# A change to a kernel

A Trainium2 kernel in raw Bass. Each change is traced through the code before it is run; then its result is given, and at the end why.

## The inputs

From the reference program:

~~~python
kernel_name = 'mk_xattn_ffn_d1_seqx_r4_1de65c'
~~~

The reference program's inputs, by name, type and shape:

~~~text
x: float32 [32, 128, 1024]
ctx_4096: float32 [32, 128, 1024]
L0_xattn_Wq: float32 [512, 128]
L0_xattn_Wk: float32 [512, 128]
L0_xattn_Wv: float32 [512, 128]
L0_xattn_Wo: float32 [128, 512]
L0_xattn_bo: float32 [128]
L0_xattn_g: float32 [1, 128, 1]
L0_ffn_weight_q4: int32 [16384, 32]
L0_ffn_weight_scale: float32 [16384, 1]
L0_ffn_bias: float32 [1024]
~~~

## The kernel

This version passes the check below. Parts that the changes do not touch are left out, as marked.

~~~python
from contextlib import ExitStack
import math
import concourse.bass as bass
from concourse import mybir
F32 = mybir.dt.float32
F32R = mybir.dt.float32r
I32 = mybir.dt.int32
ALU = mybir.AluOpType
ACT = mybir.ActivationFunctionType
AX_X = mybir.AxisListType.X
B, C, N = 32, 128, 1024
HEADS, DH = 8, 64
HID = HEADS * DH
P = 128
NC = N // P
JC = HID // P
HALF = N // 2
OUT, GROUP = 1024, 64
NG = N // GROUP
LN_EPS = 1e-5
NORM_MIN = 1e-12
SLOTS = NC
# ... lines 23 to 33 stand in the diff
W_ITERATIONS = (0, 1)
def t_delay(what, n):
    return {"qT": 0 if n < 6 else -1, "ss": -1, "kT": 1, "cT": 1, "xT": -2, "wT": 0}[what]
def t_jobs(t):
    jobs = []
    for i, slot in enumerate(T_ORDER):
        here = list(slot)
        if t in W_ITERATIONS:
            here.append(("wT", i))
        jobs += [(w, n) for w, n in here
                 if t is None or w == "wT" or 0 <= t + t_delay(w, n) < B]
    return jobs
def build(nc, x, ctx_in, wq, wk, wv, wo, bo, g, w_q4, w_scale, f_bias, out):
    x_d = x.rearrange("b c n -> (b c) n")
    c_d = ctx_in.rearrange("b c n -> (b c) n")
    out_d = out.rearrange("b c n -> (b c) n")
    q4_d = w_q4.rearrange("(a p g) j -> a p (g j)", p=P, g=NG)
    scale_d = w_scale.rearrange("(a p g) o -> p a (g o)", p=P, g=NG)
    with ExitStack() as stack:
# ... lines 53 to 71 left out
        cx = sb("cx", [P, N])
        c_hi, c_lo = sb("c_hi", [P, N], F32R), sb("c_lo", [P, N], F32R)
        cT = sb("cT", [P, NC, P])
        ek = sb("ek", [P, N])
        kT = sb("kT", [P, NC, HID])
# ... lines 77 to 80 left out
        m_s = scratch[:, 0:HID]
        a_n = scratch[:, HID:2 * HID].rearrange("p (j o) -> p j o", j=JC)
        r0 = scratch
        a_hi, a_lo = sb("a_hi", [P, JC, P], F32R), sb("a_lo", [P, JC, P], F32R)
# ... lines 85 to 87 left out
        nrm = sb("nrm", [P, N])
        xr = sb("xr", [P, N])
        x1b = sb("x1b", [P, N])
        xT_hi, xT_lo = sb("xT_hi", [P, NC, P], F32R), sb("xT_lo", [P, NC, P], F32R)
        q_max, q_rz = sb("q_max", [P, 2, HEADS]), sb("q_rz", [P, 4, HEADS])
        k_nmax, k_sum = sb("k_nmax", [P, JC]), sb("k_sum", [P, JC])
        k_sum8, k_rz = sb("k_sum8", [P, JC]), sb("k_rz", [P, JC])
        st1, mv1, ve1, rs1 = sb("st1", [P, 12]), sb("mv1", [P, 2]), sb("ve1", [P, 1]), sb("rs1", [P, 1])
        st2, mv2, ve2, rs2 = sb("st2", [P, 12]), sb("mv2", [P, 2]), sb("ve2", [P, 1]), sb("rs2", [P, 1])
        raw = kT
# ... lines 98 to 107 left out
        ob = psum("ob", [P, 512])
        x_loaded, ctx_loaded, res_loaded, stored = sem("x_loaded"), sem("ctx_loaded"), sem("res_loaded"), sem("stored")
# ... lines 110 to 113 left out
        q_logits, k_logits, m_ready, a_ready = sem("q_logits"), sem("k_logits"), sem("m_ready"), sem("a_ready")
        out_ready, y_ready = sem("out_ready"), sem("y_ready")
        turned = {w: sem(f"{w}_turned") for w in PER}
        taken = {w: sem(f"{w}_taken") for w in PER}
        q_exp, k_exp, qT_hi_done, xn_hi_done, c_hi_done = sem("q_exp"), sem("k_exp"), sem("qT_hi_done"), sem("xn_hi_done"), sem("c_hi_done")
        m_copied, a_hi_done, sq_done, sq_hi_done, o1_done = sem("m_copied"), sem("a_hi_done"), sem("sq_done"), sem("sq_hi_done"), sem("o1_done")
        norm_done, ln_done, r0_done, xT_hi_done = sem("norm_done"), sem("ln_done"), sem("r0_done"), sem("xT_hi_done")
        q_max_done, q_sub, q_sum_done, q_rz_done, k_max_done = sem("q_max_done"), sem("q_sub"), sem("q_sum_done"), sem("q_rz_done"), sem("k_max_done")
        k_sum8_done, k_rz_done, a_scaled, st1_done, mv1_done = sem("k_sum8_done"), sem("k_rz_done"), sem("a_scaled"), sem("st1_done"), sem("mv1_done")
        xn_done, clamped, r_done, o_scaled = sem("xn_done"), sem("clamped"), sem("r_done"), sem("o_scaled")
        st2_done, mv2_done, xn1_done, result = sem("st2_done"), sem("mv2_done"), sem("xn1_done"), sem("result")
        st_seen = sem("st_seen")
        q_scaled, xn_lo_done, c_lo_done, a_lo_done, sq_lo_done = sem("q_scaled"), sem("xn_lo_done"), sem("c_lo_done"), sem("a_lo_done"), sem("sq_lo_done")
        ve1_done, rs1_done, ve2_done, rs2_done, newton, x1_done, x1b_done = (
            sem("ve1_done"), sem("rs1_done"), sem("ve2_done"), sem("rs2_done"), sem("newton"), sem("x1_done"), sem("x1b_done"))
        def wait(eng, semaphore, per, t, delay, n):
            if isinstance(t, int) and t + delay >= B:
                return
            until(eng, semaphore, t * per + (delay * per + n))
# ... lines 133 to 135 left out
        def live(t, delay):
            return not isinstance(t, int) or 0 <= t + delay < B
# ... lines 138 to 150 left out
        def _(sp):
# ... lines 152 to 162 left out
            def iteration(t):
# ... lines 164 to 170 left out
                if live(t, -1):
                    until(sp, x1b_done, x1_used)
                    until(sp, xn1_done, x1_used)
                    sp.dma_start(xr[:], x_d[bass.ds(row[-1], P), :]).then_inc(res_loaded, 16)
                if live(t, 2):
                    until(sp, turned["cT"], c_turned)
                    sp.dma_start(cx[:], c_d[bass.ds(row[2], P), :]).then_inc(ctx_loaded, 16)
# ... lines 178 to 188 left out
        def _(pe):
            pe.wait_ge(ident_set, 1)
            pe.wait_ge(raw_loaded, 64)
            for which, bank in ((0, ql[0]), (1, ql[1]), (3, ob)):
# ... lines 193 to 196 left out
            for h in range(HEADS):
                r = slice(DH * (h % 2), DH * (h % 2) + DH)
                j = slice((h // 2) * P, (h // 2 + 1) * P)
                at = HALF * (h % 2) + P * (h // 2)
                mm = pe.matmul(kl[:, at:at + P], raw[r, 2, j], raw[r, 4, j], start=True, stop=True)
# ... lines 202 to 204 left out
            def iteration(t):
# ... lines 206 to 213 left out
                def bank_for(what, n):
                    at = line.index((0, what, n))
                    if at >= 2:
                        back, w, m = line[at - 2]
                        if w == "wT":
                            pe.wait_ge(taken[w], SLOTS * (t + back) + m + 1)
                        else:
                            wait(pe, taken[w], PER[w], t, back + t_delay(w, m), m + 1)
                    return tb[at % 2]
                def turn_q(i, delay):
                    wait(pe, q_scaled, 8, t, delay, i + 1)
                    bank = bank_for("qT", i)
                    for j in range(JC):
                        mm = pe.transpose(bank[:, j * P:(j + 1) * P], qs[:, i % 4, j * P:(j + 1) * P], ident[:])
                    mm.then_inc(turned["qT"], 1)
                def turn_k(j):
                    wait(pe, k_exp, 4, t, 1, j + 1)
                    for half in range(2):
                        bank = bank_for("kT", 2 * j + half)
                        for c in range(4):
# ... lines 234 to 241 stand in the diff
                            mm = pe.transpose(bank[:, c * P:(c + 1) * P], src[:, n * P:(n + 1) * P], ident[:])
                        mm.then_inc(turned[what], 1)
                def k_logit(j):
                    if j == 0:
                        wait(pe, c_lo_done, 1, t, 1, 1)
                        wait(pe, a_scaled, 2, t, 0, 2)
                    wait(pe, k_exp, 4, t, 1, j)
                    w = slice(j * P, (j + 1) * P)
                    for half in range(2):
                        m = slice(half * HALF, (half + 1) * HALF)
                        mm = three_passes(pe, kl[:, m], wkT_hi[:, w], wkT_lo[:, w], c_hi[:, m], c_lo[:, m], True, True)
                    mm.then_inc(k_logits, 1)
                def ffn(p):
                    half = p // 4
                    if p == 0:
                        wait(pe, taken["xT"], 2, t, -2, 2)
                        wait(pe, result, 2, t, -3, 2)
                        if isinstance(t, int) and t == 2:
                            pe.wait_ge(taken["wT"], 16)
                    if p == 4:
                        wait(pe, result, 2, t, -2, 1)
                    o = slice(half * HALF, (half + 1) * HALF)
                    for c in (2 * (p % 4), 2 * (p % 4) + 1):
                        mm = three_passes(pe, yb[:], xT_hi[:, c, :], xT_lo[:, c, :],
                                          wT_hi[:, c, o], wT_lo[:, c, o], c == 0, c == NC - 1)
                    if p % 4 == 3:
                        mm.then_inc(y_ready, 1)
                def m_part(p):
                    if p == 0:
                        wait(pe, taken["kT"], 8, t, 0, 8)
                        wait(pe, taken["cT"], 2, t, 0, 2)
                        wait(pe, o1_done, 2, t, -1, 1)
                    for c in (2 * p, 2 * p + 1):
                        mm = pe.matmul(ob[:], cT[:, c, :], kT[:, c, :], start=(c == 0), stop=(c == NC - 1))
                    if p == 3:
                        mm.then_inc(m_ready, 1)
                def a_part():
                    wait(pe, m_copied, 1, t, 0, 1)
                    wait(pe, k_exp, 4, t, 0, 4)
                    for j in range(JC):
                        mm = pe.matmul(kl[:, j * 2 * P:(j + 1) * 2 * P], m_s[:, j * P:(j + 1) * P],
                                       pT[:, j * 2 * P:(j + 1) * 2 * P], start=True, stop=True)
                    mm.then_inc(a_ready, 1)
                def out_half(half, delay):
                    if half == 0:
                        wait(pe, taken["qT"], 8, t, delay, 4)
                        wait(pe, a_lo_done, 1, t, delay, 1)
                        wait(pe, o1_done, 2, t, -1, 2)
                    else:
                        wait(pe, taken["qT"], 8, t, delay, 8)
                        wait(pe, m_copied, 1, t, 0, 1)
                    for j in range(JC):
                        mm = three_passes(pe, ob[:], a_hi[:, j, :], a_lo[:, j, :],
                                          qT_hi[:, half, j, :], qT_lo[:, half, j, :], j == 0, j == JC - 1)
                    mm.then_inc(out_ready, 1)
                def squares(half):
                    wait(pe, sq_lo_done, 2, t, -1, half + 1)
                    bank = bank_for("ss", half)
                    pe.matmul(bank[:], ones_r[:], sq_hi[:], start=True, stop=False)
                    pe.matmul(bank[:], ones_r[:], sq_lo[:], start=False, stop=True).then_inc(turned["ss"], 1)
                def q_logit(i, delay):
                    if i % 4 == 0:
                        wait(pe, xn_lo_done, 2, t, delay, 1 + i // 4)
                    wait(pe, q_sub, 8, t, delay, i - 1)
                    r = slice(i * P, (i + 1) * P)
                    three_passes(pe, ql[i % 2][:], xn_hi[:, r], xn_lo[:, r], wqT_hi[:], wqT_lo[:],
                                 True, True).then_inc(q_logits, 1)
                q, q_old, keys, tail, feed = live(t, 0), live(t, -1), live(t, 1), live(t, -1), live(t, -2)
# ... lines 310 to 317 stand in the diff
                        turn_q(i - 2, 0)
                    if i < 7 and q:
                        q_logit(i + 1, 0)
# ... lines 321 to 344 stand in the diff
                        if feed:
                            ffn(3)
                        if keys:
# ... lines 348 to 367 stand in the diff
                        for c in range(4):
                            mm = pe.transpose(bank[:, c * P:(c + 1) * P], w_f[:, c * P:(c + 1) * P], ident[:])
                        mm.then_inc(turned["wT"], 1)
            pipeline(pe, iteration, -1)
        def bank_of(t, what, n):
            if isinstance(t, int):
                at = sum(len(t_jobs(s)) for s in range(-1, t)) + t_jobs(t).index((what, n))
            else:
                at = sum(len(t_jobs(s)) for s in range(-1, 3)) + t_jobs(None).index((what, n))
            return tb[at % 2]
        @block.scalar
        def _(act):
            nc.scalar.preload_act_table_set("natural_log_exp_and_others")
            act.wait_ge(raw_turned, 1)
            nc.scalar.copy(wqT_hi[:], ql[0][:]).then_inc(whi_set, 1)
            act.wait_ge(raw_turned, 2)
            nc.scalar.copy(wkT_hi[:], ql[1][:]).then_inc(whi_set, 1)
            act.wait_ge(raw_turned, 3)
            nc.scalar.copy(raw[:, 4, :], ob[:]).then_inc(woT_copied, 1)
            act.wait_ge(p_ready, 1)
            nc.scalar.copy(pT[:].rearrange("p (j a o) -> p a j o", j=JC, a=2),
                           kl[:].rearrange("p (a j o) -> p a j o", j=JC, a=2)).then_inc(p_copied, 1)
            act.wait_ge(smalls_set, 3)
            def iteration(t):
                q, q_old, keys, tail, feed = live(t, 0), live(t, -1), live(t, 1), live(t, -1), live(t, -2)
                def split_q(i, delay):
                    wait(act, turned["qT"], 8, t, delay, i + 1)
                    if i % 4 == 0:
                        wait(act, out_ready, 2, t, delay - 1, i // 4 + 1)
                    nc.scalar.copy(qT_hi[:, i // 4, :, (i % 4) * P:(i % 4 + 1) * P],
                                   bank_of(t, "qT", i)[:].rearrange("p (j n) -> p j n", j=JC)).then_inc(qT_hi_done, 1)
                def q_exponent(i):
                    wait(act, q_sub, 8, t, 0, i + 1)
                    nc.scalar.activation(qs[:, i % 4, :], qs[:, i % 4, :], ACT.Exp).then_inc(q_exp, 1)
                def k_exponent(j):
                    wait(act, k_max_done, 4, t, 1, j + 1)
                    wait(act, turned["kT"], 8, t, 1, 2 * j)
                    if j == 0:
                        wait(act, k_sum8_done, 1, t, 0, 1)
                    nc.scalar.activation(ek[:], kl[:], ACT.Exp, bias=k_nmax[:, j:j + 1],
                                         accum_out=k_sum[:, j:j + 1]).then_inc(k_exp, 1)
                def copy_k(j):
                    for half in range(2):
                        wait(act, turned["kT"], 8, t, 1, 2 * j + half + 1)
                        if j == 0 and half == 0:
                            wait(act, m_ready, 1, t, 0, 1)
# ... lines 414 to 427 stand in the diff
                    wait(act, turned["ss"], 2, t, -1, half + 1)
                    if half == 0:
                        wait(act, turned["xT"], 2, t, -2, 2)
                    nc.scalar.copy(nrm[:, half * HALF:(half + 1) * HALF],
                                   bank_of(t, "ss", half)[:]).then_inc(taken["ss"], 1)
                def split_xn(half, delay):
                    h = slice(half * HALF, (half + 1) * HALF)
# ... lines 435 to 492 stand in the diff
                            if half == 0:
                                wait(act, y_ready, 2, t, -3, 2)
# ... lines 495 to 500 stand in the diff
                        a, wh = u // 2, u % 2
                        nc.scalar.copy(wT_hi[:, 4 * wh:4 * wh + 4, a * P:(a + 1) * P],
                                       bank_of(t, "wT", i)[:].rearrange("p (c k) -> p c k", c=4)).then_inc(wT_hi_done, 1)
                    if isinstance(t, int) and 0 <= SLOTS * t + i + 1 < 2 * OUT // P:
                        u = SLOTS * t + i + 1
                        until(act, w_bits, 2 * u)
                        act.dma_start(q4_i, q4_d[u // 2, :, 256 * (u % 2):256 * (u % 2) + 256]).then_inc(q4_loaded, 16)
            pipeline(act, iteration, -1)
        @block.vector
        def _(dve):
            nc.vector.memset(ones_f, 1.0).then_inc(ones_set, 1)
            nc.vector.memset(pow_half[:], -0.5).then_inc(ones_set, 1)
            nc.vector.memset(eps_c[:], LN_EPS).then_inc(ones_set, 1)
            dve.wait_ge(ones_set, 3)
            nc.vector.tensor_copy(ones_r[:], ones_f).then_inc(smalls_set, 1)
            dve.wait_ge(small_loaded, 64)
            nc.vector.tensor_scalar(g_neg[:], g_c[:], -math.sqrt(C), None, ALU.mult).then_inc(s_gneg, 1)
            nc.vector.tensor_scalar(w_s2, w_s, 2.0 / 15.0, None, ALU.mult).then_inc(smalls_set, 1)
            dve.wait_ge(s_gneg, 1)
            nc.vector.tensor_tensor(bg_neg[:], bo_c[:], g_neg[:], ALU.mult).then_inc(smalls_set, 1)
            dve.wait_ge(whi_set, 1)
            nc.vector.tensor_tensor(wqT_lo[:], ql[0][:], wqT_hi[:], ALU.subtract).then_inc(raw_copied, 1)
            dve.wait_ge(whi_set, 2)
            nc.vector.tensor_tensor(wkT_lo[:], ql[1][:], wkT_hi[:], ALU.subtract).then_inc(raw_copied, 1)
# ... lines 525 to 527 left out
            def iteration(t):
                q, q_old, keys, tail, feed = live(t, 0), live(t, -1), live(t, 1), live(t, -1), live(t, -2)
# ... lines 530 to 532 left out
                def q_subtract(i):
                    wait(dve, q_max_done, 8, t, 0, i + 1)
                    wait(dve, turned["qT"], 8, t, 0, i - 3)
                    nc.vector.tensor_tensor(heads(qs[:, i % 4, :]), heads(ql[i % 2][:]),
                                            q_max[:, i % 2, :].unsqueeze(2).to_broadcast([P, HEADS, DH]),
                                            ALU.subtract).then_inc(q_sub, 1)
                def q_total(i, delay):
                    wait(dve, q_exp, 8, t, delay, i + 1)
                    nc.vector.tensor_reduce(q_rz[:, i % 4, :], heads(qs[:, i % 4, :]), AX_X, ALU.add).then_inc(q_sum_done, 1)
                def q_reciprocal(i, delay):
                    wait(dve, q_sum_done, 8, t, delay, i + 1)
                    nc.vector.reciprocal(q_rz[:, i % 4, :], q_rz[:, i % 4, :]).then_inc(q_rz_done, 1)
                def lo_q(i, delay):
                    at = (slice(None), i // 4, slice(None), slice((i % 4) * P, (i % 4 + 1) * P))
                    wait(dve, qT_hi_done, 8, t, delay, i + 1)
                    nc.vector.tensor_tensor(qT_lo[at], bank_of(t, "qT", i)[:].rearrange("p (j n) -> p j n", j=JC),
                                            qT_hi[at], ALU.subtract).then_inc(taken["qT"], 1)
                def k_maximum(j):
                    wait(dve, k_logits, 4, t, 1, j + 1)
                    nc.vector.tensor_reduce(k_nmax[:, j:j + 1], kl[:], AX_X, ALU.max, negate=True).then_inc(k_max_done, 1)
                def normalise_x(half, delay):
                    h = slice(half * HALF, (half + 1) * HALF)
                    wait(dve, rs1_done, 1, t, delay, 1)
                    nc.vector.tensor_scalar(xa[:, h], xa[:, h], mv1[:, 0:1], rs1[:], ALU.subtract, ALU.mult
                                            ).then_inc(xn_done, 1)
                def finish(half):
                    h = slice(half * HALF, (half + 1) * HALF)
                    wait(dve, y_ready, 2, t, -2, half + 1)
                    if half == 0:
                        wait(dve, x1b_done, 1, t, -2, 1)
                    nc.vector.tensor_tensor(x1b[:, h], yb[:], x1b[:, h], ALU.add).then_inc(result, 1)
                for i in range(SLOTS):
                    if isinstance(t, int) and t in W_ITERATIONS:
                        u = SLOTS * t + i
                        a, wh = u // 2, u % 2
                        pairs = w_i.rearrange("p (n two) -> p n two", two=2)
                        dve.wait_ge(q4_loaded, 16 * (u + 1))
                        wait(dve, turned["wT"], 1, u, 0, 0)
                        nc.vector.tensor_scalar(pairs[:, :, 0], q4_i, 15, None, ALU.bitwise_and).then_inc(w_bits, 1)
                        nc.vector.tensor_scalar(pairs[:, :, 1], q4_i, 4, 15, ALU.logical_shift_right,
                                                ALU.bitwise_and).then_inc(w_bits, 1)
                    if i == 0 and q_old:
                        q_total(7, -1)
                    if i > 0 and q:
# ... lines 577 to 605 stand in the diff
                        for head in range(2):
                            r = slice(DH * head, DH * (head + 1))
# ... lines 608 to 638 stand in the diff
                            nc.vector.bn_stats(st2[:, 6 * half:6 * half + 6], xr[:, half * HALF:(half + 1) * HALF]).then_inc(st2_done, 1)
# ... lines 640 to 657 stand in the diff
                        nc.vector.tensor_tensor(wT_lo[at], bank_of(t, "wT", i)[:].rearrange("p (c k) -> p c k", c=4),
                                                wT_hi[at], ALU.subtract).then_inc(taken["wT"], 1)
            pipeline(dve, iteration, -1)
        @block.gpsimd
        def _(pool):
            pool.wait_ge(ones_set, 3)
            nc.gpsimd.affine_select(out=ident[:], in_=ones_f, compare_op=ALU.is_equal, fill=0.0, base=0,
                                    pattern=[[-1, P]], channel_multiplier=1).then_inc(ident_set, 1)
            pool.wait_ge(small_loaded, 64)
            def iteration(t):
                q, q_old, keys, tail, feed = live(t, 0), live(t, -1), live(t, 1), live(t, -1), live(t, -2)
                def scale_q(i, delay):
                    wait(pool, q_rz_done, 8, t, delay, i + 1)
                    v = qs[:, i % 4, :].rearrange("p (h d) -> p h d", h=HEADS)
                    nc.gpsimd.tensor_tensor(v, v, q_rz[:, i % 4, :].unsqueeze(2).to_broadcast([P, HEADS, DH]),
                                            ALU.mult).then_inc(q_scaled, 1)
                def lo_xn(half, delay):
# ... lines 675 to 682 stand in the diff
                    nc.gpsimd.tensor_tensor(ve[:], mv[:, 1:2], eps_c[:], ALU.add).then_inc(ve_done, 1)
# ... lines 684 to 703 stand in the diff
                        nc.gpsimd.tensor_tensor(x1b[:], xr[:], bias_bc[:], ALU.add).then_inc(x1b_done, 1)
                    if i == 2 and keys:
                        deviation(1, mv1_done, mv1, ve1_done, ve1, rs1_done, rs1)
# ... lines 707 to 721 stand in the diff
                        pool.wait_ge(w_scaled, u + 1)
                        v = w_f.rearrange("p (g e) -> p g e", e=GROUP)
                        nc.gpsimd.tensor_tensor(v, v, w_s[:, a, 8 * wh:8 * wh + 8].unsqueeze(2).to_broadcast([P, 8, GROUP]),
                                                ALU.subtract).then_inc(w_ready, 1)
            pipeline(pool, iteration, -1)
_INS = ["x", "ctx_4096", "L0_xattn_Wq", "L0_xattn_Wk", "L0_xattn_Wv", "L0_xattn_Wo", "L0_xattn_bo", "L0_xattn_g",
        "L0_ffn_weight_q4", "L0_ffn_weight_scale", "L0_ffn_bias"]
def kernel(**inputs):
    import numpy as _np
    import concourse.bacc as _bacc
    from concourse import mybir as _mybir
    from concourse.bass_utils import run_bass_kernel_spmd as _run
    nc = _bacc.Bacc("TRN2", target_bir_lowering=False, num_devices=1)
    arrays, args = {}, []
    for name in _INS:
# ... lines 737 to 743 left out
~~~

## The check

Each version is built for the chip and then run in the instruction-level simulator with its race detector on. The run must end, and the outputs must be finite and agree with the reference within bounds. A version can fail by a data race, a semaphore race, a deadlock, NaN or inf, wrong values, a read of memory that it has not written, or a refusal by the build. The simulator fills memory that was never written with NaN and refuses most reads of bytes that still belong to an earlier tile.

## Change 1, to the kernel above

~~~diff
--- before.py
+++ after.py
@@ -23,11 +23,11 @@
 T_ORDER = [
     [("qT", 6), ("xT", 0), ("xT", 1)],
     [("ss", 0), ("qT", 7)],
-    [("qT", 0)],
+    [("qT", 0), ("ss", 1)],
     [("qT", 1)],
-    [("ss", 1), ("qT", 2), ("kT", 0), ("kT", 1)],
-    [("qT", 3), ("cT", 0), ("cT", 1), ("kT", 2), ("kT", 3)],
-    [("qT", 4), ("kT", 4), ("kT", 5)],
+    [("qT", 2), ("kT", 0), ("kT", 1)],
+    [("qT", 3), ("cT", 0), ("kT", 2), ("kT", 3)],
+    [("qT", 4), ("cT", 1), ("kT", 4), ("kT", 5)],
     [("qT", 5), ("kT", 6), ("kT", 7)],
 ]
 PER = {"qT": 8, "ss": 2, "kT": 8, "cT": 2, "xT": 2, "wT": 8}
@@ -234,8 +234,8 @@
                             n = 4 * half + c
                             mm = pe.transpose(bank[:, c * P:(c + 1) * P], ek[:, n * P:(n + 1) * P], ident[:])
                         mm.then_inc(turned["kT"], 1)
-                def turn_rows(what, src):
-                    for half in range(2):
+                def turn_rows(what, src, halves):
+                    for half in halves:
                         bank = bank_for(what, half)
                         for c in range(4):
                             n = 4 * half + c
@@ -310,8 +310,6 @@
                 for i in range(SLOTS):
                     if i == 1 and tail:
                         squares(0)
-                    if i == 4 and tail:
-                        squares(1)
                     if i < 2 and q_old:
                         turn_q(i + 6, -1)
                     if i >= 2 and q:
@@ -321,24 +319,26 @@
                     if i == 7 and keys:
                         q_logit(0, 1)
                     if i == 0:
+                        if feed:
+                            wait(pe, xn1_done, 1, t, -2, 1)
+                            turn_rows("xT", nrm, (0, 1))
                         if q:
                             m_part(0)
                             m_part(1)
-                        if feed:
-                            wait(pe, xn1_done, 1, t, -2, 1)
-                            turn_rows("xT", nrm)
                     if i == 1:
                         if q:
                             m_part(2)
                             m_part(3)
                         if feed:
                             ffn(0)
-                            ffn(1)
-                    if i == 2:
                         if q_old:
                             out_half(1, -1)
+                    if i == 2:
                         if feed:
+                            ffn(1)
                             ffn(2)
+                        if tail:
+                            squares(1)
                         if q:
                             a_part()
                     if i == 3:
@@ -348,20 +348,20 @@
                             k_logit(0)
                         if feed:
                             ffn(4)
-                    if i == 5 and keys:
-                        wait(pe, ctx_loaded, 16, t, 1, 16)
-                        turn_rows("cT", cx)
                     if 4 <= i <= 6:
+                        if i > 4 and keys:
+                            wait(pe, ctx_loaded, 16, t, 1, 16)
+                            turn_rows("cT", cx, (i - 5,))
                         if feed:
                             ffn(i + 1)
                         if keys:
                             turn_k(i - 4)
                             k_logit(i - 3)
                     if i == 7:
+                        if q:
+                            out_half(0, 0)
                         if keys:
                             turn_k(3)
-                        if q:
-                            out_half(0, 0)
                     if isinstance(t, int) and t in W_ITERATIONS:
                         pe.wait_ge(w_ready, SLOTS * t + i + 1)
                         bank = bank_for("wT", i)
@@ -414,14 +414,14 @@
                         nc.scalar.copy(kT[:, 4 * half:4 * half + 4, j * P:(j + 1) * P],
                                        bank_of(t, "kT", 2 * j + half)[:].rearrange("p (c k) -> p c k", c=4)
                                        ).then_inc(taken["kT"], 1)
-                def leave_out(half):
-                    wait(act, out_ready, 2, t, -1, half + 1)
-                    wait(act, sq_lo_done, 2, t, -1, half)
+                def leave_out(half, delay):
+                    wait(act, out_ready, 2, t, delay, half + 1)
+                    wait(act, sq_lo_done, 2, t, delay, half)
                     nc.scalar.activation(sq[:], ob[:], ACT.Square, bias=bo_c[:]).then_inc(sq_done, 1)
-                    wait(act, turned["ss"], 2, t, -1, half)
+                    wait(act, turned["ss"], 2, t, delay, half)
                     nc.scalar.activation(sq_hi[:], ob[:], ACT.Square, bias=bo_c[:]).then_inc(sq_hi_done, 1)
                     if half == 0:
-                        wait(act, x1_done, 1, t, -2, 1)
+                        wait(act, x1_done, 1, t, delay - 1, 1)
                     nc.scalar.activation(o1[:, half * HALF:(half + 1) * HALF], ob[:], ACT.Identity,
                                          bias=bg_neg[:], scale=g_neg[:]).then_inc(o1_done, 1)
                 def copy_squares(half):
@@ -435,58 +435,20 @@
                     wait(act, xn_done, 2, t, delay, half + 1)
                     wait(act, q_logits, 8, t, delay - 1, 4 * half + 4)
                     nc.scalar.copy(xn_hi[:, h], xa[:, h]).then_inc(xn_hi_done, 1)
+                def copy_c(half):
+                    wait(act, turned["cT"], 2, t, 1, half + 1)
+                    nc.scalar.copy(cT[:, 4 * half:4 * half + 4, :],
+                                   bank_of(t, "cT", half)[:].rearrange("p (c k) -> p c k", c=4)
+                                   ).then_inc(taken["cT"], 1)
                 for i in range(SLOTS):
-                    if i in (0, 3) and tail:
-                        leave_out(0 if i == 0 else 1)
                     if i >= 4 and keys:
                         k_exponent(i - 4)
                     if i == 1 and tail:
                         copy_squares(0)
-                    if i == 4 and tail:
-                        copy_squares(1)
                     if i < 2 and q_old:
                         split_q(i + 6, -1)
                     if i >= 2 and q:
                         split_q(i - 2, 0)
-                    if q:
-                        q_exponent(i)
-                    if i == 2 and q:
-                        wait(act, m_ready, 1, t, 0, 1)
-                        wait(act, o_scaled, 1, t, -2, 1)
-                        nc.scalar.copy(m_s[:], ob[:]).then_inc(m_copied, 1)
-                    if i == 3 and q:
-                        wait(act, a_scaled, 2, t, 0, 2)
-                        wait(act, out_ready, 2, t, -1, 2)
-                        nc.scalar.copy(a_hi[:], a_n[:]).then_inc(a_hi_done, 1)
-                    if i == 5 and keys:
-                        for half in range(2):
-                            wait(act, turned["cT"], 2, t, 1, half + 1)
-                            if half == 0:
-                                wait(act, m_ready, 1, t, 0, 1)
-                            nc.scalar.copy(cT[:, 4 * half:4 * half + 4, :],
-                                           bank_of(t, "cT", half)[:].rearrange("p (c k) -> p c k", c=4)
-                                           ).then_inc(taken["cT"], 1)
-                    if i >= 4 and keys:
-                        copy_k(i - 4)
-                    if i == 4 and tail:
-                        wait(act, taken["ss"], 2, t, -1, 2)
-                        nc.scalar.activation(nrm[:], nrm[:], ACT.Sqrt).then_inc(norm_done, 1)
-                        nc.scalar.preload_act_table_set("natural_log_exp_and_others")
-                    if i == 5 and tail:
-                        wait(act, clamped, 1, t, -1, 1)
-                        wait(act, a_ready, 1, t, 0, 1)
-                        wait(act, a_lo_done, 1, t, 0, 1)
-                        nc.scalar.activation(r0[:], nrm[:], ACT.Ln).then_inc(ln_done, 1)
-                        wait(act, ln_done, 1, t, -1, 1)
-                        nc.scalar.activation(r0[:], r0[:], ACT.Exp, scale=-1.0).then_inc(r0_done, 1)
-                    if i == 0 and q:
-                        split_xn(1, 0)
-                    if i == 5 and keys:
-                        split_xn(0, 1)
-                    if i == 1 and keys:
-                        wait(act, ctx_loaded, 16, t, 1, 16)
-                        wait(act, k_logits, 4, t, 0, 4)
-                        nc.scalar.copy(c_hi[:], cx[:]).then_inc(c_hi_done, 1)
                     if i == 0 and feed:
                         for half in range(2):
                             wait(act, turned["xT"], 2, t, -2, half + 1)
@@ -495,6 +457,44 @@
                             nc.scalar.copy(xT_hi[:, 4 * half:4 * half + 4, :],
                                            bank_of(t, "xT", half)[:].rearrange("p (c k) -> p c k", c=4)
                                            ).then_inc(xT_hi_done, 1)
+                    if q:
+                        q_exponent(i)
+                    if i == 0 and q:
+                        split_xn(1, 0)
+                    if i == 1 and keys:
+                        wait(act, ctx_loaded, 16, t, 1, 16)
+                        wait(act, k_logits, 4, t, 0, 4)
+                        nc.scalar.copy(c_hi[:], cx[:]).then_inc(c_hi_done, 1)
+                    if i == 1 and q:
+                        wait(act, m_ready, 1, t, 0, 1)
+                        wait(act, o_scaled, 1, t, -2, 1)
+                        nc.scalar.copy(m_s[:], ob[:]).then_inc(m_copied, 1)
+                    if i == 2 and tail:
+                        leave_out(1, -1)
+                    if i == 3 and tail:
+                        copy_squares(1)
+                        wait(act, taken["ss"], 2, t, -1, 2)
+                        nc.scalar.activation(nrm[:], nrm[:], ACT.Sqrt).then_inc(norm_done, 1)
+                        nc.scalar.preload_act_table_set("natural_log_exp_and_others")
+                    if i == 3 and q:
+                        wait(act, a_scaled, 2, t, 0, 2)
+                        wait(act, out_ready, 2, t, -1, 2)
+                        nc.scalar.copy(a_hi[:], a_n[:]).then_inc(a_hi_done, 1)
+                    if 5 <= i <= 6 and keys:
+                        copy_c(i - 5)
+                    if i == 7 and q:
+                        leave_out(0, 0)
+                    if i >= 4 and keys:
+                        copy_k(i - 4)
+                    if i == 4 and tail:
+                        wait(act, clamped, 1, t, -1, 1)
+                        wait(act, a_ready, 1, t, 0, 1)
+                        wait(act, a_lo_done, 1, t, 0, 1)
+                        nc.scalar.activation(r0[:], nrm[:], ACT.Ln).then_inc(ln_done, 1)
+                        wait(act, ln_done, 1, t, -1, 1)
+                        nc.scalar.activation(r0[:], r0[:], ACT.Exp, scale=-1.0).then_inc(r0_done, 1)
+                    if i == 5 and keys:
+                        split_xn(0, 1)
                     if isinstance(t, int) and t in W_ITERATIONS:
                         u = SLOTS * t + i
                         act.wait_ge(turned["wT"], u + 1)
@@ -577,29 +577,44 @@
                         q_total(i - 1, 0)
                     if q:
                         q_maximum(i)
+                    if i == 0 and q_old:
+                        q_reciprocal(7, -1)
+                    if i > 0 and q:
+                        q_reciprocal(i - 1, 0)
+                    if q:
+                        q_subtract(i)
                     if isinstance(t, int) and t in W_ITERATIONS:
                         dve.wait_ge(w_bits, 2 * (u + 1))
                         nc.vector.tensor_tensor(
                             w_f.rearrange("p (g e) -> p g e", e=GROUP), w_i.rearrange("p (g e) -> p g e", e=GROUP),
                             w_s2[:, a, 8 * wh:8 * wh + 8].unsqueeze(2).to_broadcast([P, 8, GROUP]),
                             ALU.mult).then_inc(w_scaled, 1)
-                    if i == 0 and q:
-                        wait(dve, k_exp, 4, t, 0, 4)
-                        nc.vector.tensor_scalar(k_sum8[:], k_sum[:], math.sqrt(DH), None, ALU.mult).then_inc(k_sum8_done, 1)
-                    if i == 0 and q_old:
-                        q_reciprocal(7, -1)
-                    if i > 0 and q:
-                        q_reciprocal(i - 1, 0)
-                    if q:
-                        q_subtract(i)
-                    if i == 0 and q:
-                        wait(dve, k_sum8_done, 1, t, 0, 1)
-                        nc.vector.reciprocal(k_rz[:], k_sum8[:]).then_inc(k_rz_done, 1)
-                        normalise_x(1, 0)
                     if i == 2 and keys:
                         wait(dve, x_loaded, 16, t, 1, 16)
                         for half in range(2):
                             nc.vector.bn_stats(st1[:, 6 * half:6 * half + 6], xa[:, half * HALF:(half + 1) * HALF]).then_inc(st1_done, 1)
+                    if i < 2 and q_old:
+                        lo_q(i + 6, -1)
+                    if i >= 2 and q:
+                        lo_q(i - 2, 0)
+                    if i == 0 and feed:
+                        for half in range(2):
+                            at = slice(4 * half, 4 * half + 4)
+                            wait(dve, xT_hi_done, 2, t, -2, half + 1)
+                            nc.vector.tensor_tensor(xT_lo[:, at, :], bank_of(t, "xT", half)[:].rearrange("p (c k) -> p c k", c=4),
+                                                    xT_hi[:, at, :], ALU.subtract).then_inc(taken["xT"], 1)
+                    if i == 0 and q:
+                        wait(dve, k_exp, 4, t, 0, 4)
+                        nc.vector.tensor_scalar(k_sum8[:], k_sum[:], math.sqrt(DH), None, ALU.mult).then_inc(k_sum8_done, 1)
+                        normalise_x(1, 0)
+                        wait(dve, k_sum8_done, 1, t, 0, 1)
+                        nc.vector.reciprocal(k_rz[:], k_sum8[:]).then_inc(k_rz_done, 1)
+                    if i == 2 and keys:
+                        wait(dve, st1_done, 2, t, 1, 2)
+                        dve.sem_inc(st_seen, 1)
+                        nc.vector.bn_aggr(mv1[:], st1[:]).then_inc(mv1_done, 1)
+                    if i == 3 and feed:
+                        finish(0)
                     if i == 3 and q:
                         wait(dve, a_ready, 1, t, 0, 1)
                         wait(dve, k_rz_done, 1, t, 0, 1)
@@ -608,31 +623,23 @@
                             nc.vector.tensor_tensor(
                                 a_n[r], kl[r].rearrange("p (j a o) -> p j a o", j=JC, a=2)[:, :, head, :],
                                 k_rz[r, :].unsqueeze(2).to_broadcast([DH, JC, P]), ALU.mult).then_inc(a_scaled, 1)
-                    if i < 2 and q_old:
-                        lo_q(i + 6, -1)
-                    if i >= 2 and q:
-                        lo_q(i - 2, 0)
-                    if i == 2 and keys:
-                        wait(dve, st1_done, 2, t, 1, 2)
-                        dve.sem_inc(st_seen, 1)
-                        nc.vector.bn_aggr(mv1[:], st1[:]).then_inc(mv1_done, 1)
-                    if i == 5 and tail:
+                    if i == 4 and keys:
+                        normalise_x(0, 1)
+                    if i == 4 and tail:
                         wait(dve, norm_done, 1, t, -1, 1)
                         nc.vector.tensor_scalar(nrm[:], nrm[:], NORM_MIN, None, ALU.max).then_inc(clamped, 1)
-                    if i == 3 and feed:
-                        finish(0)
-                    if i == 4 and keys:
-                        normalise_x(0, 1)
                     if i == 6 and tail:
                         wait(dve, newton, 1, t, -1, 1)
                         nc.vector.scalar_tensor_tensor(out=nrm[:], in0=nrm[:], scalar=-2.0, in1=r0[:],
                                                        op0=ALU.add, op1=ALU.mult).then_inc(r_done, 1)
-                    if 3 <= i <= 6 and keys:
-                        k_maximum(i - 3)
                     if i == 6 and tail:
                         wait(dve, r_done, 1, t, -1, 1)
                         wait(dve, o1_done, 2, t, -1, 2)
                         nc.vector.tensor_tensor(o1[:], o1[:], nrm[:], ALU.mult).then_inc(o_scaled, 1)
+                    if 3 <= i <= 6 and keys:
+                        k_maximum(i - 3)
+                    if i == 7 and feed:
+                        finish(1)
                     if i == 7 and tail:
                         wait(dve, x1_done, 1, t, -1, 1)
                         for half in range(2):
@@ -640,18 +647,9 @@
                         wait(dve, st2_done, 2, t, -1, 2)
                         dve.sem_inc(st_seen, 1)
                         nc.vector.bn_aggr(mv2[:], st2[:]).then_inc(mv2_done, 1)
-                    if i == 0 and feed:
-                        wait(dve, rs2_done, 1, t, -2, 1)
+                        wait(dve, rs2_done, 1, t, -1, 1)
                         nc.vector.tensor_scalar(nrm[:], xr[:], mv2[:, 0:1], rs2[:], ALU.subtract, ALU.mult
                                                 ).then_inc(xn1_done, 1)
-                    if i == 7 and feed:
-                        finish(1)
-                    if i == 0 and feed:
-                        for half in range(2):
-                            at = slice(4 * half, 4 * half + 4)
-                            wait(dve, xT_hi_done, 2, t, -2, half + 1)
-                            nc.vector.tensor_tensor(xT_lo[:, at, :], bank_of(t, "xT", half)[:].rearrange("p (c k) -> p c k", c=4),
-                                                    xT_hi[:, at, :], ALU.subtract).then_inc(taken["xT"], 1)
                     if isinstance(t, int) and t in W_ITERATIONS:
                         at = (slice(None), slice(4 * wh, 4 * wh + 4), slice(a * P, (a + 1) * P))
                         dve.wait_ge(wT_hi_done, u + 1)
@@ -675,8 +673,8 @@
                     h = slice(half * HALF, (half + 1) * HALF)
                     wait(pool, xn_hi_done, 2, t, delay, half + 1)
                     nc.gpsimd.tensor_tensor(xn_lo[:, h], xa[:, h], xn_hi[:, h], ALU.subtract).then_inc(xn_lo_done, 1)
-                def lo_squares(half):
-                    wait(pool, sq_hi_done, 2, t, -1, half + 1)
+                def lo_squares(half, delay):
+                    wait(pool, sq_hi_done, 2, t, delay, half + 1)
                     nc.gpsimd.tensor_tensor(sq_lo[:], sq[:], sq_hi[:], ALU.subtract).then_inc(sq_lo_done, 1)
                 def deviation(delay, mv_done, mv, ve_done, ve, rs_done, rs):
                     wait(pool, mv_done, 1, t, delay, 1)
@@ -684,20 +682,18 @@
                     wait(pool, ve_done, 1, t, delay, 1)
                     nc.gpsimd.tensor_tensor(rs[:], ve[:], pow_half[:], ALU.pow).then_inc(rs_done, 1)
                 for i in range(SLOTS):
-                    if i == 0 and feed:
-                        deviation(-2, mv2_done, mv2, ve2_done, ve2, rs2_done, rs2)
                     if i == 0 and q_old:
                         scale_q(7, -1)
                     if i > 0 and q:
                         scale_q(i - 1, 0)
-                    if i in (0, 3) and tail:
-                        lo_squares(0 if i == 0 else 1)
+                    if i == 2 and tail:
+                        lo_squares(1, -1)
                     if i == 0 and q:
                         lo_xn(1, 0)
                     if i == 1 and keys:
                         wait(pool, c_hi_done, 1, t, 1, 1)
                         nc.gpsimd.tensor_tensor(c_lo[:], cx[:], c_hi[:], ALU.subtract).then_inc(c_lo_done, 1)
-                    if i == 1 and feed:
+                    if i == 2 and feed:
                         wait(pool, stored, 16, t, -3, 16)
                         if isinstance(t, int) and t == 2:
                             pool.wait_ge(turned["wT"], 16)
@@ -707,15 +703,19 @@
                     if i == 3 and q:
                         wait(pool, a_hi_done, 1, t, 0, 1)
                         nc.gpsimd.tensor_tensor(a_lo[:], a_n[:], a_hi[:], ALU.subtract).then_inc(a_lo_done, 1)
-                    if i == 5 and tail:
+                    if i == 4 and tail:
                         wait(pool, r0_done, 1, t, -1, 1)
                         nc.gpsimd.tensor_tensor(nrm[:], nrm[:], r0[:], ALU.mult).then_inc(newton, 1)
                     if i == 5 and keys:
                         lo_xn(0, 1)
-                    if i == 7 and tail:
+                    if i == 6 and tail:
                         wait(pool, o_scaled, 1, t, -1, 1)
                         wait(pool, res_loaded, 16, t, -1, 16)
                         nc.gpsimd.tensor_tensor(xr[:], o1[:], xr[:], ALU.add).then_inc(x1_done, 1)
+                    if i == 7 and tail:
+                        deviation(-1, mv2_done, mv2, ve2_done, ve2, rs2_done, rs2)
+                    if i == 7 and q:
+                        lo_squares(0, 0)
                     if isinstance(t, int) and t in W_ITERATIONS:
                         u = SLOTS * t + i
                         a, wh = u // 2, u % 2
~~~

### Trace

**1. The hunks in order.**
- T_ORDER: ss1 moves from slot 4 to slot 2, cT1 from slot 5 to slot 6. This sets the tb bank parity.
- `turn_rows` takes `halves`.
- PE: squares(1) moves from i=4 to i=2. The xT turns precede m_part. out_half(1) moves to i=1, ffn(1) to i=2. cT is split over i=5 and 6. out_half(0,0) precedes turn_k(3).
- ACT: leave_out takes a delay. Half 0 runs at i=7 of its own t, half 1 at i=2 of the next. m_s moves to i=1, copy_squares(1) and Sqrt to i=3, Ln/Exp to i=4. copy_c is split and loses its `m_ready` wait. The xT copies come earlier.
- DVE: reordered. clamped at i=4, and the nrm write (xn1) moves from i=0 of t+1 to i=7 of t.
- Pool: lo_squares(0,0) and deviation(-1) at i=7, lo_squares(1) at i=2, x1b at i=2, newton at i=4, x1 at i=6.

**2. Does the PE issue tb jobs in T_ORDER's order?** Slot 0: turn_q(6), xT0, xT1. Slot 1: ss0, qT7. Slot 2: turn_q(0), then squares(1). Slot 3: qT1. Slot 4: qT2, kT0, kT1, since `if i > 4 and keys` skips cT. Slot 5: qT3, cT0 from `(i - 5,)`, kT2, kT3. Slot 6: qT4, cT1, kT4, kT5. Slot 7: qT5, kT6, kT7. wT is last in each slot. All match, and the total stays 22, an even number, so steady parity holds. The building of `line` is left out.

**3. Do the two-back bank waits close a cycle?**
- xT1 needs qT6 taken. DVE i=0 runs lo_q(6,-1) before its xT subtraction, and ACT runs split_q(6) before the xT copies.
- ss0 needs xT0; qT7 needs xT1. Both are taken in DVE slot 0.
- qT0 needs ss0, which copy_squares(0) takes at ACT i=1. ss1 needs qT7, DVE i=1.
- qT2 needs ss1: copy_squares(1), ACT i=3.
- kT1 needs qT2: lo_q(2) in DVE slot 4, before clamped and k_maximum.
- kT3 needs cT0: ACT i=5 runs copy_c(0) before copy_k(1). kT5 needs cT1: the same at i=6.
- kT7 needs qT5: lo_q(5) comes before finish(1) and the x1 wait in DVE slot 7.
- With wT at t=1: ss1 needs wT1, wT2 needs qT0, cT0 needs wT4, wT5 needs kT2. Each is taken earlier.

No cycle appears here.

**4. The ob bank.** Sequence for t: m_part (i=0) waits `o1_done, 2, t, -1, 1`, that is 2t-1, row t-1 half 0 read out at i=7 of t-1. ACT copies m_s at i=1. out_half(1,-1) waits `m_copied` = t+1. leave_out(1,-1) waits out_ready 2t. out_half(0,0) waits o1_done 2t. leave_out(0,0) waits out_ready 2t+1. For t=5 the o1_done thresholds are 9, then 10.

What of t=B=32, where `wait` drops m_copied? out_half(1,-1) still waits taken qT for its eighth piece. That follows DVE lo_q(7), which follows qT_hi_done from ACT split_q(7) at t=32. That copy stands behind leave_out(0,0) of t=31 on ACT, whose queue is strict FIFO by the Trainium skill's PSUM page. The bank's read is past.

**5. sq, sq_hi, sq_lo.** leave_out(0,0) writes sq after sq_lo_done ≥ 2t and sq_hi after turned ss ≥ 2t, so squares(1) of row t-1 is finished. leave_out(1,-1) uses 2t-1 for both; squares(0) stands at the head of PE i=1. lo_squares writes sq_lo only after sq_hi_done, which follows the turned wait. The increments alternate in one order: half 0 (pool i=7), half 1 (pool i=2 of the next t).

**6. o1 and x1.** o1 half 0 for row t is written at i=7 after `x1_done, 1, t, delay - 1, 1` = t, so row t-1 has been added by the pool at i=6. Half 1 follows later. o_scaled at i=6 waits o1_done 2t, both halves of row t-1. At t=0 the x1_done threshold is 0. Ordered.

**7. Does slot 7 hang?** ACT: k_exponent(3), split_q(5), q_exponent(7), leave_out(0,0). Its inputs are PE out_half(0,0), behind turn_q(5) and q_logit(0,1), and pool x1 of i=6. DVE waits x1_done, then makes mv2, then waits rs2 from the pool's deviation, which precedes lo_squares(0,0). Nothing there depends on DVE's later work. At slot 2, pool lo_squares(1) needs ACT leave_out(1), which needs PE out_half(1) of slot 1; squares(1) is last but a_part on the PE. It closes.

**8. nrm.** xn1 of row t-1 is written at t, i=7. Earlier users are newton, r_done and o_scaled; x1_done, awaited before it, follows o_scaled. The PE waits xn1_done = t-1 for row t-2 at t: one increment per tail iteration gives exactly that. copy_squares(0) waits `turned["xT"], 2, t, -2, 2` before overwriting. mv2 and rs2: deviation(-1) reads mv2 before rs2_done, and the next bn_aggr is an iteration later, after x1_done.

**9. xr and x1b.** xr of row t-2 is read by xn1 (t-1, i=7) and by the pool x1b (t, i=2). SP reloads only after both semaphores; the value of `x1_used` is in left-out lines. Pool x1 at i=6 waits res_loaded. x1b waits stored for row t-3, and finish(0) at i=3 waits x1b_done. A reload delayed to i=2 holds no earlier work: pool i=2 needs only slot 1 and 2 products that do not need SP's later loads.

**10. scratch.** m_s at i=1 waits o_scaled t-1, so r0 of the previous iteration is read. r0 at i=4 waits a_ready and a_lo_done; a_hi is read on ACT before. clamped comes from DVE i=4, which waits norm_done from ACT i=3. newton and r_done follow.

**11. The lost `m_ready` in copy_c.** Is cT overwritten under m_part? ACT has already waited `m_ready` = t+1 at i=1, and in copy_k(0) at i=4. At t=-1 there is no m_part. cx: the PE took c_lo_done in k_logit(0) before either cT turn, so SP's wait on turned cT covers the pool's read.

**12. Remaining places.** a_hi waits out_ready 2t; a_lo follows a_hi. split_q(0) waits 2t-1, split_q(4) waits 2t, so qT halves are free. ffn(0) to ffn(7) occur once each; ffn(4) waits finish(0). DVE i=3 puts finish(0) before a_scaled, and PE ffn(3) precedes k_logit(0), so no cycle. xT_hi waits y_ready of row t-3. k_sum8, normalise_x(1), k_rz: the k_sum8_done wait remains. The w buffers' aliases are left out; leave_out first writes o1 and sq at t=0 rather than t=1, within, not before, the W iterations.

**13. Weighing.** No race, hang or misordered bank came out of the printed lines. The riskiest new access is out_half(1,-1) at i=1 writing ob soon after m_s is read. `wait(pe, m_copied, 1, t, 0, 1)` closes it, and taken qT does so at t=32. Residual doubt lies in SP's left-out lines and the aliases. The forecast is a pass.

Verdict before the run: it passes the check (chance of passing: 85 in 100).

### Result

The version deadlocked.

~~~text
DeadlockException: Deadlock detected!
simulate(): machine quiescent with 29 timeline(s) still parked — deadlock:
  core 0 I-2253: parked on SemWait { wait: SyncWait { sync_type: semaphore, id: 127, ant_name: Some("qT_turned"), wait_mode: sem_ge_imm, wait_value: Some(10), wait_reg: None }, receive_overhead_ns: 8 }
  core 0 I-3164: parked on SemWait { wait: SyncWait { sync_type: semaphore, id: 141, ant_name: Some("qT_hi_done"), wait_mode: sem_ge_imm, wait_value: Some(10), wait_reg: None }, receive_overhead_ns: 7 }
  core 0 I-3992: parked on SemWait { wait: SyncWait { sync_type: semaphore, id: 145, ant_name: Some("a_hi_done"), wait_mode: sem_ge_imm, wait_value: Some(2), wait_reg: None }, receive_overhead_ns: 35 }
[cut]
~~~

## Trying a fix

The Activation queue waits for `qT_turned` 10, `split_q(1, 0)` at t=1, i=3; Vector's `qT_hi_done` 10 is `lo_q(1, 0)` behind it, and Pool waits for `a_hi_done` 2. The PE's own line is cut. At t=1 no xT job is live and wT stands last in each slot, so with `("ss", 1)` in slot 2 the order is qT0, ss1, wT2, qT1. `turn_q(1, 0)` thus waits in `bank_for` for `taken["ss"]` 2. Only `copy_squares(1)` gives that, and the change put it behind `split_q(i - 2, 0)` at i=3: a cycle. The copy has to precede `split_q` there, as `copy_squares(0)` does at i=1. Moving it keeps the new T_ORDER. The other printed two-back pairs show no such inversion.

~~~diff
--- before.py
+++ after.py
@@ -446,4 +446,6 @@
                     if i == 1 and tail:
                         copy_squares(0)
+                    if i == 3 and tail:
+                        copy_squares(1)
                     if i < 2 and q_old:
                         split_q(i + 6, -1)
@@ -473,5 +475,4 @@
                         leave_out(1, -1)
                     if i == 3 and tail:
-                        copy_squares(1)
                         wait(act, taken["ss"], 2, t, -1, 2)
                         nc.scalar.activation(nrm[:], nrm[:], ACT.Sqrt).then_inc(norm_done, 1)
~~~

`copy_squares(1)` now waits only for `squares(1)` of PE slot 2, fed by `leave_out(1, -1)` and `lo_squares(1, -1)` of slot 2, all ahead of it, so `turn_q(1, 0)` gets its bank. No count changes, and `nrm` is still protected by the xT wait of the first half. The risk is a second fault past t=1 that the deadlock hid, in the left-out SP lines or the aliases of the W buffers; it looks modest. Chance of passing: 85 in 100.

The patched version passed the check.

The run confirms that the wait cycle is gone and that no fault behind it shows in the check, though the patched version was not run on a chip. The patch cures the fault and keeps the change's new slots. It gives up one small freedom: in iterations without wT jobs, `split_q(1, 0)` now also queues behind `copy_squares(1)`, which the bank order there does not ask for. The copy's wait for `squares(1)` holds nothing further back, since the PE issues `squares(1)` before `turn_q(1, 0)`.

## Why change 1 failed

The deciding rule comes from the code's bank rotation and from ACT's in-order queue, which the Trainium skill's PSUM page states as strict FIFO: the copy that frees a bank has to stand ahead of any wait for the job that needs that bank. Before the change, ss1 stood directly before qT2, so kT0 waited for it, and `copy_squares(1)` at i == 4 preceded `split_q(2, 0)`. A chip would hang on the same waits (not run).

The trace in hindsight. Step 3 went wrong. It listed "With wT at t=1: ss1 needs wT1, wT2 needs qT0, cT0 needs wT4, wT5 needs kT2" and skipped qT1, which needs ss1 there. The line "qT2 needs ss1: copy_squares(1), ACT i=3" is right only without wT. "Each is taken earlier" holds for the four jobs listed, but the taker of ss1 was never placed against `split_q(1, 0)` in ACT slot 3.

The diff shows that order: `split_q(i - 2, 0)` first, `copy_squares(1)` later in the same slot. Step 1 gave the new slots but not the order inside ACT slot 3. "No cycle appears here", the claim of no hang in step 13 and the forecast of a pass are false.

To carry over. When jobs on a two-bank rotation are reordered, write out the two-back job of every entry for each kind of iteration, the extra-job ones included. Then check that the releasing copy stands on its in-order engine before any wait that only the job it releases, or work behind that job, can satisfy.
